# A change to a kernel

A Trainium2 kernel in raw Bass. Each change is traced through the code before it is run; then its result is given, and at the end why.

## The inputs

The reference program's inputs, by name, type and shape:

~~~text
x: float32 [4, 256, 256]
fside_BxSxS_0: float32 [4, 256, 256]
cond_512: float32 [4, 64]
L0_cond_w: float32 [256]
L0_cond_u: float32 [256]
L0_attn_W: float32 [256, 256]
L0_attn_g1: float32 [16]
L0_attn_g2: float32 [16]
L0_attn_g3: float32 [16]
L0_cond2_w: float32 [256]
L0_cond2_u: float32 [256]
L0_ffn_weight: bfloat16 [256, 256]
L0_ffn_bias: bfloat16 [256]
L1_cond_w: float32 [256]
L1_cond_u: float32 [256]
L1_attn_w_q: float32 [256, 256]
L1_attn_w_k: float32 [256, 256]
L1_attn_w_v: float32 [256, 256]
L1_attn_w_o: float32 [256, 256]
L1_cond2_w: float32 [256]
L1_cond2_u: float32 [256]
L1_ffn_w1: float32 [1024, 256]
L1_ffn_w2: float32 [256, 1024]
~~~

## The kernel

This version passes the check below. Parts that the changes do not touch are left out, as marked.

~~~python
from contextlib import ExitStack
import numpy as np
import concourse.bass as bass
from concourse import mybir
ALU = mybir.AluOpType
ACT = mybir.ActivationFunctionType
AX = mybir.AxisListType.X
F32 = mybir.dt.float32
BF16 = mybir.dt.bfloat16
F16 = mybir.dt.float16
UP = 1024.0
FP8 = mybir.dt.float8e4
P = 128
B, T, C = 4, 256, 256
HALF = C // P
TT = T // P
SEG = HALF * T
N = B * SEG
H, D = 16, 16
SLOT = 32
CH = 4
PAIRS = H // 2
LAYERS = 4
HID = 4 * C
EXP30 = float(np.exp(np.float32(30.0)))
ROUND = 12582912.0
EPS_RMS = float(np.finfo(np.float32).eps)
EPS_Q8 = 1e-6
EPS_BIT = 1e-5
BLOCKED = -1e30
QSCALE = float(D) ** -0.5
LOADS = ["ld_k0", "ld_k1", "ld_k2", "ld_k3", "ld_x0", "ld_x1", "ld_x2", "ld_x3", "ld_vec", "ld_cond",
         "ld_ident", "ld_gains", "ld_gcol", "ld_attn0", "ld_ffn0", "ld_attn1", "ld_rope", "ld_w1", "ld_w2"]
STEPS = [
    "cond_sum", "cond_tanh", "decay_exp", "ek_raw", "ekv_done", "decay_ready", "decay_edge", "prep_done",
    "pool_chain", "dve_chain", "act_chain", "pads_set",
    "m_done", "mv_done", "scan_done", "den_early", "num_early", "mid_added0", "mid_added1", "mid_added2", "back_added0", "back_added1",
    "back_added2", "ln_done", "rec_done", "gate_ready",
    "tanh_done", "a_done", "x_done",
    "proj0_done", "sq0_done", "ss0_done", "rs0_done", "k0_done", "v0_done", "ktr0_done", "kT0_done", "qT0_done",
    "gains_done", "ln_bias","qk0_done", "e0_done", "sums_done", "pv0_done", "y0_done", "ytr0_done", "yT0_done",
    "out0_done", "vcols_done", "rows0_done", "turned0_done",
    "amax_done", "w8max_done", "w8bc_done", "w8_done", "xmax_done", "xbc_done", "xq8_done", "ffn0_done", "y8_done",
    "qkproj_done", "vproj_done", "v_ones", "rope_done", "qkp_done", "padq_done", "v1_done", "qtr_done", "qTb_done", "ktr_done",
    "kT1_done", "kTb_done", "mx_mm_done", "negmax_done", "qre_done", "qT1_done", "s1_done", "e1_done",
    "pv1_done", "rows1_done", "turned1_done", "y1_done", "ytr1_done", "yT1_done", "out1_done",
    "wabs_done", "wsum_done", "wscale_done", "wround_done", "wq_done", "tok_done", "x3_done", "xqb_done",
    "xqtr_done", "xqT_done", "hid_done", "relu_done", "rowscale_done", "sqr_done", "hq_done", "hqtr_done",
    "hqT_done", "ffn1_done", "res_done", "stored0", "stored1",
]
def build(nc, xT_d, kT_d, vec_d, cond_d, gains_d, gcol_d, attn0_d, ffn0_d, bias0_d, attn1_d, w1_d, w2_d,
          ident_d, rope_d, out_d):
    ctx = ExitStack()
    with ctx:
        def sb(name, shape, dt=F32):
            return ctx.enter_context(nc.sbuf_tensor(name, shape, dt))
        S = {n: ctx.enter_context(nc.semaphore(n)) for n in LOADS + STEPS}
        xT = sb("xT", [P, N])
        kT = sb("kT", [P, N])
        sg = sb("sg", [P, N])
        ek = sb("ek", [P, N])
        vf = sb("vf", [P, N])
        ekv = sb("ekv", [P, N])
        G = [sb(f"G{l}", [P, N]) for l in range(LAYERS)]
        RING = 3
        DT = [sb(f"DT{i}", [P, SEG + 8]) for i in range(2)]
        mid = sb("mid", [P, RING, 2, SEG])
        fwd = sb("fwd", [P, RING, 2, SEG])
        bwd = sb("bwd", [P, RING, 2, SEG])
        halfs = sb("halfs", [P, 2 * CH * T])
# ... lines 71 to 81 left out
        ones = sb("ones", [P, P])
# ... lines 83 to 111 left out
        wsc = cond[:, 2, 16:24]
# ... lines 113 to 120 left out
        bfv = halfs[:].bitcast(BF16).rearrange("p (n c t) -> p n c t", n=4, c=CH)
        qTb = [bfv[:, 0], bfv[:, 1]]
        kTb = [bfv[:, 2], bfv[:, 3]]
# ... lines 124 to 144 stand in the diff
        hqT = [kT[:, HID + i * HID // 2:HID + (i + 1) * HID // 2].bitcast(BF16) for i in range(2)]
        PS = ctx.enter_context(nc.psum_tensor("PS", [P, 4, 512], F32))
        PM = ctx.enter_context(nc.psum_tensor("PM", [P, 2, 512], F32))
        PO = ctx.enter_context(nc.psum_tensor("PO", [P, 2, 512], F32))
        def seg(b, lo=0, n=SEG):
            return slice(b * SEG + lo, b * SEG + lo + n)
        def wkv_at(n):
            return n // B, n % B, n % RING
        EARLY = 2
        WKV0 = {4 * i: EARLY + i for i in range(PAIRS)}
        WKV1 = {-18: 10, -12: 11, -6: 12, -2: 13, 2: 14, 5: 15}
        def steps0(p, lag):
            return [n for at, n in WKV0.items() if at + lag == p]
        def steps1(p, lag):
# ... lines 159 to 164 stand in the diff
            return vt[:, buf, row, :]
# ... lines 166 to 171 stand in the diff
        AT_K = (-13, -9, 3, 11)
        TILES = B * TT
# ... lines 174 to 192 left out
        def due(slots, p):
            return [i for i, at in enumerate(slots) if at == p]
# ... lines 195 to 198 left out
        def _(sp):
            for b in range(B):
                sp.dma_start(kT[:, seg(b)], kT_d[:, seg(b)]).then_inc(S[f"ld_k{b}"], 16)
                if b == 0:
                    sp.dma_start(cond[:], cond_d.partition_broadcast(P)).then_inc(S["ld_cond"], 16)
                    sp.dma_start(vec[:], vec_d).then_inc(S["ld_vec"], 16)
            for b in range(B):
                sp.dma_start(xT[:, seg(b)], xT_d[:, seg(b)]).then_inc(S[f"ld_x{b}"], 16)
            sp.dma_start(w0[:], attn0_d).then_inc(S["ld_attn0"], 16)
            sp.dma_start(ident[:], ident_d).then_inc(S["ld_ident"], 16)
            sp.dma_start(gains[:], gains_d.partition_broadcast(P)).then_inc(S["ld_gains"], 16)
            sp.dma_start(gcol[:], gcol_d).then_inc(S["ld_gcol"], 16)
# ... lines 211 to 222 stand in the diff
            for i in range(2):
                sp.wait_ge(S[f"stored{i}"], 16 * B * TT // 2)
        @block.gpsimd
        def _(pool):
            count = [0]
            def link(ins):
                count[0] += 1
                ins.then_inc(S["pool_chain"], 1)
                pool.wait_ge(S["pool_chain"], count[0])
            def wkv(n):
# ... lines 233 to 242 stand in the diff
                    pool.wait_ge(S["pv0_done"], CH * (b - 1))
                nc.gpsimd.tensor_tensor(vt[:, b % 2, :, 0:D], kp[:, b % 2, 0:TT * H, 0:D],
                                        gains[:, 2, None, :].broadcast_to([P, TT * H, D]),
                                        ALU.mult).then_inc(S["v0_done"], 1)
            nc.gpsimd.memset(lnmin[:], 2.0 ** -60).then_inc(S["ln_bias"], 1)
            nc.gpsimd.memset(epsc[:], EPS_RMS).then_inc(S["pads_set"], 1)
            for i in range(2):
                nc.gpsimd.memset(DT[i][:, 0:SEG + 1:T], 0.0).then_inc(S["decay_edge"], 1)
            pool.wait_ge(S["cond_tanh"], 1)
            nc.gpsimd.tensor_scalar(fb[:], cth[:], 0.05, 0.45, ALU.mult, ALU.add).then_inc(S["decay_ready"], 1)
            link(nc.gpsimd.tensor_scalar(dtf[:], cth[:], 0.25, 0.75, ALU.mult, ALU.add))
            pool.wait_ge(S["decay_exp"], 2)
            for l in range(LAYERS):
                nc.gpsimd.tensor_tensor(dec[:, l], dw[:, l, None, :].broadcast_to([P, B, HALF]),
                                        dtf[:, :, None].broadcast_to([P, B, HALF]),
                                        ALU.mult).then_inc(S["decay_ready"], 1)
            nc.gpsimd.memset(kp[:, 0], 0.0).then_inc(S["pads_set"], 1)
            nc.gpsimd.memset(kp[:, 1], 0.0).then_inc(S["pads_set"], 1)
            nc.gpsimd.memset(ones[:], 1.0).then_inc(S["pads_set"], 1)
# ... lines 262 to 292 left out
        def _(act):
            nc.scalar.preload_act_table_set("exp_and_others")
            def tanh(s, b):
                if s == 0:
                    act.wait_ge(S[f"ld_x{b}"], 16)
                else:
                    act.wait_ge(S["x_done"], B * (s - 1) + b + 1)
# ... lines 300 to 303 left out
                if s == 3:
                    act.wait_ge(S["vproj_done"], b + 1)
# ... lines 306 to 317 stand in the diff
                if n >= 2:
                    act.wait_ge(S["scan_done"], 4 * (n - 1))
                nc.scalar.activation(DT[n % 2][:, 0:SEG].rearrange("p (h t) -> p h t", t=T)[:, :, 1:T],
                                     dec[:, l, b, :, None].broadcast_to([P, HALF, T - 1]),
                                     ACT.Copy).then_inc(S["prep_done"], 1)
            def wkv(n):
                l, b, r = wkv_at(n)
                if n < EARLY:
                    act.wait_ge(S["den_early"], n + 1)
                else:
                    act.wait_ge(S[f"back_added{r}"], added(n))
                nc.scalar.activation(fwd[:, r, 0], fwd[:, r, 0], ACT.Ln, bias=lnmin[:]).then_inc(S["ln_done"], 1)
                act.wait_ge(S["ln_done"], n + 1)
                nc.scalar.activation(fwd[:, r, 0], fwd[:, r, 0], ACT.Exp, scale=-1.0).then_inc(S["rec_done"], 1)
            for b in range(B):
                act.wait_ge(S[f"ld_k{b}"], 16)
                nc.scalar.activation(ek[:, seg(b)], kT[:, seg(b)], ACT.Exp).then_inc(S["ek_raw"], 1)
                if b == 0:
                    act.wait_ge(S["ld_vec"], 16)
                    nc.scalar.activation(ew[:], vec[:, 0], ACT.Exp).then_inc(S["decay_exp"], 1)
                    act.wait_ge(S["decay_exp"], 1)
                    nc.scalar.activation(dw[:], ew[:], ACT.Exp, scale=-1.0).then_inc(S["decay_exp"], 1)
                    act.wait_ge(S["cond_sum"], 1)
                    nc.scalar.activation(cth[:], csum[:], ACT.Tanh, scale=0.5).then_inc(S["cond_tanh"], 1)
# ... lines 342 to 350 left out
            def rms(b):
# ... lines 352 to 354 left out
                act.wait_ge(S["pads_set"], 2)
                nc.scalar.activation(sq, PM[:, 0, :], ACT.Square).then_inc(S["sq0_done"], 1)
# ... lines 357 to 359 left out
                act.wait_ge(S["pads_set"], 3)
                nc.scalar.activation(rs[:], ss[:], ACT.Ln, scale=1.0 / D, bias=epsc[:]).then_inc(S["rs0_done"], 1)
                act.wait_ge(S["rs0_done"], 2 * b + 1)
                nc.scalar.activation(rs[:], rs[:], ACT.Exp, scale=-0.5).then_inc(S["rs0_done"], 1)
            def kT_copy(b):
# ... lines 365 to 368 left out
                nc.scalar.activation(khigh[b % 2], rows, ACT.Copy).then_inc(S["kT0_done"], 1)
                nc.scalar.activation(qhigh[b % 2], rows, ACT.Copy, scale=gq[:]).then_inc(S["kT0_done"], 1)
            def yT_copy(b, turned, used, done):
# ... lines 372 to 374 left out
                nc.scalar.activation(yT[:], PM[:, 1, :].rearrange("p (h t) -> p h t", h=HALF),
                                     ACT.Copy).then_inc(S[done], 1)
            def rows_copy(q, ready, used, done):
                act.wait_ge(S[ready], q + 1)
# ... lines 379 to 390 stand in the diff
                    prepare(n)
                if p < B * PAIRS:
# ... lines 393 to 395 left out
                    if p % 2 == 0:
                        nc.scalar.activation(E[:, p % 4], PS[:, 2 * (p % 2):2 * (p % 2) + 2, :], ACT.Exp,
                                             bias=negc[:], scale=escale[:]).then_inc(S["e0_done"], 1)
                    else:
# ... lines 400 to 402 left out
                        for i in range(2):
                            for v in range(TT):
                                nc.scalar.activation(E[:, p % 4, i, v * T:(v + 1) * T], PS[:, 2 + i, v * T:(v + 1) * T],
                                                     ACT.Exp, bias=negc[:], scale=escale[:],
                                                     accum_out=rsum[:, q % 2, 2 + i, v:v + 1]).then_inc(S["e0_done"], 1)
# ... lines 408 to 419 left out
            for b in range(B):
                act.wait_ge(S["ffn0_done"], b + 1)
                nc.scalar.activation(y8[:, b], PS[:, b, :], ACT.Copy, scale=sc8[:, 5:6]).then_inc(S["y8_done"], 1)
                if b >= 1:
                    tanh(2, b - 1)
# ... lines 425 to 435 stand in the diff
                    act.wait_ge(S["ffn1_done"], t - 1)
                nc.scalar.activation(hqT[t % 2], PO[:, 0, :].bitcast(BF16), ACT.Copy,
                                     bias=-128.0).then_inc(S["hqT_done"], 1)
            def square(t):
# ... lines 440 to 444 left out
                nc.scalar.activation(hsq[t], hrelu[t], ACT.Square).then_inc(S["sqr_done"], 1)
            def x3_copy(b):
                act.wait_ge(S["tok_done"], b + 1)
                nc.scalar.activation(x3tok[b], PM[:, 1, :].rearrange("p (u c) -> p u c", u=TT),
                                     ACT.Copy).then_inc(S["x3_done"], 1)
            for p in SLOTS1:
# ... lines 451 to 467 left out
                if 0 <= p < B * PAIRS:
                    if p >= 4:
                        act.wait_ge(S["pv1_done"], (p - 4) // 2 + 1)
                    for i in range(2):
                        act.wait_ge(S["s1_done"], 2 * p + i + 1)
                        nc.scalar.activation(E[:, p % 4, i, 0:384], PS[:, i, 0:384], ACT.Exp,
                                             scale=QSCALE).then_inc(S["e1_done"], 1)
                if p % 2 == 0 and 0 <= p // 2 - 2 < B * CH:
                    rows_copy(p // 2 - 2, "pv1_done", "turned1_done", "rows1_done")
                for bb in due(AT_V, p):
# ... lines 478 to 482 left out
                    nc.scalar.activation(vt[:, bb % 3, :, 0:D], PM[:, 0, :].rearrange("p (h d) -> p h d", d=D),
                                         ACT.Copy).then_inc(S["v1_done"], 1)
                for bb in due(AT_Q, p):
# ... lines 486 to 488 left out
                    nc.scalar.activation(qTb[bb % 2], PM[:].rearrange("p k (c t) -> p (k c) t", t=T),
                                         ACT.Copy).then_inc(S["qTb_done"], 1)
                for bb in due(AT_K, p):
# ... lines 492 to 496 left out
                    nc.scalar.activation(kTb[bb % 2], PM[:].rearrange("p k (c t) -> p (k c) t", t=T),
                                         ACT.Copy).then_inc(S["kTb_done"], 1)
                    nc.scalar.activation(kT1[bb % 3][:], PM[:].rearrange("p k (c t) -> p (k c) t", t=T),
                                         ACT.Copy).then_inc(S["kT1_done"], 1)
                if j == 5 and 0 <= b + 1 < B:
                    bb = b + 1
                    act.wait_ge(S["qre_done"], bb + 1)
                    if bb >= 2:
# ... lines 505 to 512 stand in the diff
            def link(ins):
                count[0] += 1
                ins.then_inc(S["dve_chain"], 1)
                dve.wait_ge(S["dve_chain"], count[0])
            def gate(n):
                l, b, r = wkv_at(n)
                dve.wait_ge(S["rec_done"], n + 1)
                if n < EARLY:
                    dve.wait_ge(S["num_early"], n + 1)
                nc.vector.scalar_tensor_tensor(G[l][:, seg(b)], fwd[:, r, 0], 1e8, fwd[:, r, 1], ALU.min,
                                               ALU.mult).then_inc(S["gate_ready"], 1)
            def inputs(n):
                l, b, r = wkv_at(n)
                if l == 0:
                    dve.wait_ge(S["ek_raw"], b + 1)
                    dve.wait_ge(S["decay_ready"], 1)
                    link(nc.vector.tensor_scalar(vf[:, seg(b)], kT[:, seg(b)], fb[:, b:b + 1], None, ALU.mult))
                    link(nc.vector.tensor_scalar(ek[:, seg(b)], ek[:, seg(b)], EXP30, None, ALU.min))
# ... lines 531 to 540 stand in the diff
            def ahead(n, i):
                l, b, r = wkv_at(n)
                src = (ek, ekv)[i]
                nc.vector.tensor_tensor_scan(fwd[:, r, i], DT[n % 2][:, 0:SEG], src[:, seg(b)], 0.0, ALU.mult,
                                             ALU.add).then_inc(S["scan_done"], 1)
# ... lines 546 to 560 stand in the diff
                for n in steps(p, 1):
                    for i in range(2):
                        ahead(n, i)
# ... lines 564 to 566 left out
            def gated(s, b):
                dve.wait_ge(S["tanh_done"], B * s + b + 1)
                dve.wait_ge(S["gate_ready"], B * s + b + 1)
                nc.vector.scalar_tensor_tensor(sg[:, seg(b)], sg[:, seg(b)], 1.0, G[s][:, seg(b)], ALU.add,
                                               ALU.mult).then_inc(S["a_done"], 1)
            def normed(b):
                dve.wait_ge(S["sq0_done"], b + 1)
                nc.vector.tensor_reduce(ss[:], sq.rearrange("p (h d) -> p h d", d=D), AX, ALU.add).then_inc(S["ss0_done"], 1)
                dve.wait_ge(S["rs0_done"], 2 * b + 2)
                dve.wait_ge(S["pads_set"], 3)
# ... lines 577 to 585 left out
            def low_parts(b):
                dve.wait_ge(S["kT0_done"], 2 * b + 2)
                rows = PM[:].rearrange("p k (c t) -> p (k c) t", t=T)
                nc.vector.scalar_tensor_tensor(khl[b % 2], khigh[b % 2], gcol[:, 2:3], rows, ALU.mult,
                                               ALU.add).then_inc(S["qT0_done"], 1)
                nc.vector.scalar_tensor_tensor(qlow[b % 2], rows, gq[:], qhigh[b % 2], ALU.mult,
                                               ALU.subtract).then_inc(S["qT0_done"], 1)
            def residual(done, n, s, b):
                dve.wait_ge(S[done], n)
                nc.vector.tensor_tensor(xT[:, seg(b)], PM[:, 1, :], xT[:, seg(b)], ALU.add).then_inc(S["x_done"], 1)
            dve.wait_ge(S["ld_cond"], 16)
            nc.vector.tensor_reduce(csum[:], cond[:], AX, ALU.add).then_inc(S["cond_sum"], 1)
# ... lines 598 to 614 left out
            link(nc.vector.reciprocal(gq[:], gmax[:]))
            link(nc.vector.tensor_scalar(gq[:], gq[:], gcol[:, 0:1], gcol[:, 1:2], ALU.mult, ALU.mult))
            nc.vector.tensor_scalar(gains[:, 2], gains[:, 2], 1 / UP, None, ALU.mult).then_inc(S["gains_done"], 1)
# ... lines 618 to 621 left out
            summed(1, 0, "den_early")
            ahead(1, 1)
            behind(1, 1)
# ... lines 625 to 630 stand in the diff
                ins = nc.vector.tensor_reduce(rsum[:, q % 2, 0:2, :],
                                              E[:, p % 4].rearrange("p i (v t) -> p i v t", v=TT), AX, ALU.add)
                ins.then_inc(S["sums_done"], 1)
            def v_over_sums(q):
# ... lines 635 to 637 left out
                link(nc.vector.reciprocal(rrec[:, q % 4], rsum[:, q % 2]))
# ... lines 639 to 641 left out
                nc.vector.tensor_tensor(rows[:, :, :, D:2 * D], rows[:, :, :, 0:D],
                                        rrec[:, q % 4].rearrange("p g v -> p v g")[:, :, :, None]
                                        .broadcast_to([P, TT, 4, D]), ALU.mult).then_inc(S["vcols_done"], 1)
            def group_out(q):
# ... lines 646 to 655 left out
                nc.vector.tensor_tensor(ytok[:, :, c * 64:(c + 1) * 64].rearrange("p u (g d) -> p u g d", g=4),
                                        rows[:, :, :, D:2 * D], ytmp[:], ALU.add).then_inc(S["y0_done"], 1)
            def gated_max(b):
                gated(1, b)
                dve.wait_ge(S["a_done"], B + b + 1)
                link(nc.vector.tensor_reduce(pm[:, b:b + 1], sg[:, seg(b)], AX, ALU.max, apply_absolute_value=True))
            def weight8():
                dve.wait_ge(S["w8bc_done"], 1)
                link(nc.vector.tensor_reduce(sc8[:, 2:3], PM[:, 0, 0:P], AX, ALU.max))
                link(nc.vector.tensor_scalar(sc8[:, 2:3], sc8[:, 2:3], EPS_Q8, None, ALU.max))
                link(nc.vector.reciprocal(sc8[:, 6:7], sc8[:, 2:3]))
                nc.vector.tensor_scalar(w8q[:], w8[:], sc8[:, 6:7], None, ALU.mult,
# ... lines 668 to 673 stand in the diff
                    weight8()
                if B * PAIRS + 5 <= p < 2 * B + B * PAIRS:
# ... lines 676 to 691 left out
                if p == 2:
# ... lines 693 to 695 left out
                    nc.vector.tensor_reduce(sc8[:, 0:1], w8[:].rearrange("p h c -> p (h c)"), AX, ALU.max,
                                            apply_absolute_value=True).then_inc(S["w8max_done"], 1)
            gated_max(B - 1)
            nc.vector.tensor_reduce(sc8[:, 1:2], pm[:], AX, ALU.max).then_inc(S["xmax_done"], 1)
# ... lines 700 to 704 left out
            for b in range(B):
                nc.vector.tensor_scalar(xq8[:, seg(b)], sg[:, seg(b)], sc8[:, 7:8], None,
                                        ALU.mult, saturate=False).then_inc(S["xq8_done"], 1)
            for b in range(B):
# ... lines 709 to 712 left out
                nc.vector.tensor_tensor(xT[:, seg(b)], xT[:, seg(b)], y8[:, b], ALU.add).then_inc(S["x_done"], 1)
                if 1 <= b <= 2:
                    gated(2, b - 1)
            def rotary(b, u):
# ... lines 717 to 726 left out
                nc.vector.tensor_tensor(rot2[u][:, :, hd:D], ps[:, :, 0:hd],
                                        rope[:, u, 1, None, hd:D].broadcast_to([P, rows, hd]),
                                        ALU.mult).then_inc(S["rope_done"], 1)
                dve.wait_ge(S["rope_done"], TT * b + u + 1)
                dve.wait_ge(S["padq_done"], b + 1)
                for n in range(2):
                    nc.vector.tensor_tensor(kp[:, b % 2, (n * TT + u) * H:(n * TT + u + 1) * H, 0:D],
                                            rot1[u][:, n * H:(n + 1) * H, :], rot2[u][:, n * H:(n + 1) * H, :],
                                            ALU.add).then_inc(S["qkp_done"], 1)
            def negmax(n):
# ... lines 737 to 740 left out
                for u, (lo, hi) in enumerate(((0, P), (P, 3 * P))):
                    at0 = max_bank(n)
                    nc.vector.tensor_reduce(kp[:, b % 2, u * H + 2 * j:u * H + 2 * j + 2, D], PS[:, at0:at0 + 2, lo:hi], AX,
                                            ALU.max, negate=True).then_inc(S["negmax_done"], 1)
            def heads_out(q):
# ... lines 746 to 748 left out
                link(nc.vector.reciprocal(rrec[:, q % 4].rearrange("p g u -> p u g"), rows[:, :, :, D]))
                if b >= 1 and c == 0:
                    dve.wait_ge(S["ytr1_done"], b)
                nc.vector.tensor_tensor(ytok[:, :, c * 64:(c + 1) * 64].rearrange("p u (g d) -> p u g d", g=4),
# ... lines 753 to 774 stand in the diff
                    dve.wait_ge(S["xqtr_done"], b - 1)
                dve.wait_ge(S["tok_done"], b + 1)
                a = PM[:, 0, :].rearrange("p (u c) -> p u c", u=TT)
                link(nc.vector.tensor_reduce(f[:, 0], a, AX, ALU.max, apply_absolute_value=True))
                link(nc.vector.tensor_scalar(f[:, 1], f[:, 0], EPS_BIT, None, ALU.max))
# ... lines 780 to 788 stand in the diff
            def xqT_copy(b):
                dve.wait_ge(S["xqtr_done"], b + 1)
                nc.vector.tensor_copy(xqT[b].rearrange("p u k t -> p (u k t)"),
                                      PM[:, 0, 0:SEG // 2].bitcast(BF16)).then_inc(S["xqT_done"], 1)
            def relu(t):
# ... lines 794 to 801 left out
                nc.vector.tensor_scalar(hrelu[t], PS[:, at0:at0 + 2, :], 0.0, None, ALU.max,
                                        ALU.max, accum_out=f[:, 6, u:u + 1]).then_inc(S["relu_done"], 1)
# ... lines 804 to 812 left out
            def hidden_q(t):
# ... lines 814 to 817 left out
                nc.vector.tensor_scalar(hqb[t % 4], hsq[t], fs[:, b, 10, u:u + 1], 128.0, ALU.mult,
                                        ALU.add).then_inc(S["hq_done"], 1)
            def final(t):
                b, u = divmod(t, TT)
                dve.wait_ge(S["ffn1_done"], t + 1)
                dve.wait_ge(S["x3_done"], b + 1)
                if t >= 2:
                    dve.wait_ge(S[f"stored{t % 2}"], 16 * (t // 2))
                nc.vector.scalar_tensor_tensor(otile[:, t % 2], PO[:, 1, u * C:(u + 1) * C], fs[:, b, 11, u:u + 1], x3tok[b][:, u],
                                               ALU.mult, ALU.add).then_inc(S["res_done"], 1)
# ... lines 828 to 830 left out
            for p in SLOTS1:
# ... lines 832 to 846 left out
                for t in due(HIDDEN_Q, p):
                    hidden_q(t)
                for t in due(FINAL, p):
# ... lines 850 to 852 left out
                for bb in due(AT_QK, p):
                    if bb == 0:
# ... lines 855 to 870 stand in the diff
        @block.tensor
        def _(pe):
            def project0(b):
# ... lines 874 to 876 left out
                else:
                    pe.wait_ge(S["qT0_done"], 2 * b)
# ... lines 879 to 883 left out
            def turn(b, first, done, wait):
# ... lines 885 to 891 left out
                ins.then_inc(S[done], 1)
            def scores0(p):
                b, j = divmod(p, PAIRS)
                c = j // 2
                if j == 0:
                    pe.wait_ge(S["qT0_done"], 2 * b + 2)
# ... lines 898 to 918 left out
            def turn_rows(q, ready, done):
# ... lines 920 to 923 left out
                ins.then_inc(S[done], 1)
            def turn_y(b, done, wait):
# ... lines 926 to 931 left out
                ins.then_inc(S[done], 1)
            def project_out(w, ready, n, done):
                pe.wait_ge(S[ready], n)
                for o in range(HALF):
                    for k in range(HALF):
                        ins = nc.tensor.matmul(PM[:, 1, o * T:(o + 1) * T], w[:, k, o * P:(o + 1) * P], yT[:, k, :],
                                               start=(k == 0), stop=(k == HALF - 1))
                ins.then_inc(S[done], 1)
# ... lines 940 to 944 left out
            turn(0, 0, "ktr0_done", [("k0_done", 1)])
            for p in range(SLOTS0):
# ... lines 947 to 952 stand in the diff
                    values0((p - 3) // 2)
                if j == 1 and b + 1 < B:
                    project0(b + 1)
                if j == 4 and b + 1 < B:
                    turn(b + 1, 0, "ktr0_done", [("k0_done", b + 2)] + ([("x_done", b - 1)] if b >= 2 else []))
                if j == 6 and 1 <= b <= B:
                    turn_y(b - 1, "ytr0_done", [("y0_done", CH * b), ("qT0_done", 2 * min(b + 2, B))])
                if j == 7 and 1 <= b <= B:
                    project_out(w0[:, 1], "yT0_done", b, "out0_done")
                if p == (B - 1) * PAIRS:
                    pe.wait_ge(S["qT0_done"], 2 * B)
# ... lines 964 to 980 left out
            def project_qk(b):
# ... lines 982 to 986 left out
                if b >= 2:
                    pe.wait_ge(S["qT1_done"], b - 1)
# ... lines 989 to 1058 left out
            def token_rows(b):
                pe.wait_ge(S["a_done"], 3 * B + b + 1)
                pe.wait_ge(S["x_done"], 2 * B + b + 1)
                pe.wait_ge(S["qT1_done"], min(b + 3, B))
                pe.wait_ge(S["wscale_done"], 1)
                if b >= 1:
                    pe.wait_ge(S["xqT_done"], b)
                    pe.wait_ge(S["x3_done"], b)
# ... lines 1067 to 1071 left out
                ins.then_inc(S["tok_done"], 1)
            def turn_x(b):
                pe.wait_ge(S["xqb_done"], b + 1)
# ... lines 1075 to 1080 left out
            def hidden(t):
                b, u = divmod(t, TT)
                pe.wait_ge(S["xqT_done"], b + 1)
                pe.wait_ge(S["wq_done"], 2)
# ... lines 1085 to 1109 left out
            def down(t):
# ... lines 1111 to 1116 left out
                for k in range(HID // P):
                    ins = nc.tensor.matmul(PO[:, 1, u * C:(u + 1) * C], hqT[t % 2][:, k * P:(k + 1) * P], w2q[:, k * C:(k + 1) * C],
                                           start=(k == 0), stop=(k == HID // P - 1))
                ins.then_inc(S["ffn1_done"], 1)
            for p in SLOTS1:
                b, j = p // PAIRS, p % PAIRS
                if 0 <= p < B * PAIRS:
# ... lines 1124 to 1135 stand in the diff
                    values1((p - 3) // 2)
                for bb in due(AT_QK, p):
                    project_qk(bb)
                for bb in due(AT_V, p):
                    project_v(bb)
                for bb in due(AT_Q, p):
                    turn(bb, 0, "qtr_done", [("qkp_done", 2 * TT * (bb + 1)), ("padq_done", bb + 1), ("v1_done", bb + 1)])
                for bb in due(AT_K, p):
# ... lines 1144 to 1150 stand in the diff
                                             ("qT1_done", min(bb + 3, B))] + ([("x3_done", bb)] if bb >= 1 else []))
                for bb in due(PROJ_OUT1, p):
                    project_out(w1a[:, :, 3, :], "yT1_done", bb + 1, "out1_done")
                for bb in due(TOKENS, p):
                    token_rows(bb)
                for bb in due(TURN_X, p):
                    turn_x(bb)
                for t in due(HIDDEN, p):
# ... lines 1159 to 1172 left out
    both = np.stack([np.concatenate([cos, cos], 1), np.concatenate([-sin, sin], 1)], 1)
# ... lines 1174 to 1209 left out
~~~

## The check

Each version is built for the chip and then run in the instruction-level simulator with its race detector on. The run must end, and the outputs must be finite and agree with the reference within bounds. A version can fail by a data race, a semaphore race, a deadlock, NaN or inf, wrong values, a read of memory that it has not written, or a refusal by the build. The simulator fills memory that was never written with NaN and refuses most reads of bytes that still belong to an earlier tile. The race detector takes semaphore waits and drains, with what follows from them, as order. Queue order serves between TensorE's matmuls and transposes, except in the row-tile case below; on another engine it does not order a compute instruction's write after an earlier compute instruction's read, whatever the distance. It also counts as data races, when nothing orders them, two engines on one PSUM bank and 32-partition quadrant, reads included; two matmuls from different row tiles of one tiling mode into one bank and quadrant; and two Pool instructions in which different Q7 cores both read or both write the same 16 partitions, the cores being counted from each operand's start partition. A wait on an engine's compute instruction covers its earlier compute instructions. Most reads of SBUF or PSUM bytes last written under another tensor's name are refused, padding included.

## Change 1, to the kernel above

~~~diff
--- before.py
+++ after.py
@@ -124,21 +124,21 @@
         rot1 = [G[1][:, i * SEG:(i + 1) * SEG].rearrange("p (h d) -> p h d", d=D) for i in range(2)]
         rot2 = [G[1][:, (2 + i) * SEG:(3 + i) * SEG].rearrange("p (h d) -> p h d", d=D) for i in range(2)]
         w1a = G[0][:, :].rearrange("p (h n c) -> p h n c", h=HALF, n=4)
-        otile = mid[:, 2, 0, :].rearrange("p (i c) -> p i c", i=2)
+        otile = ek[:, 0:SEG].rearrange("p (i c) -> p i c", i=2)
         xq8 = E[:, 0, 0, :].bitcast(FP8)
         y8 = E[:, 1, :, :].rearrange("p r c -> p (r c)").bitcast(BF16).rearrange("p (b c) -> p b c", b=B)
-        w1f = ek[:, :]
-        w2f = ekv[:, :]
-        w1q = vf[:, 0:N // 2].bitcast(BF16)
-        w2q = vf[:, N // 2:N].bitcast(BF16)
+        w1f = G[3][:, :]
+        w2f = halfs[:, :]
+        w1q = mid[:, 2].rearrange("p n c -> p (n c)").bitcast(BF16)
+        w2q = bwd[:, 2].rearrange("p n c -> p (n c)").bitcast(BF16)
         x3tok = [G[2][:, i * SEG:(i + 1) * SEG].rearrange("p (u c) -> p u c", u=TT) for i in range(B)]
-        xrnd = [fwd[:, 0, i, :].rearrange("p (u c) -> p u c", u=TT) for i in range(2)]
-        xqb = [mid[:, 0, i, 0:SEG // 2].bitcast(BF16).rearrange("p (u c) -> p u c", u=TT) for i in range(2)]
-        xqT = [bwd[:, 0, i // 2, (i % 2) * SEG // 2:(i % 2 + 1) * SEG // 2].bitcast(BF16)
+        xrnd = G[1][:, 0:SEG].rearrange("p (u c) -> p u c", u=TT)
+        xqb = [G[1][:, (2 + i) * SEG // 2:(3 + i) * SEG // 2].bitcast(BF16).rearrange("p (u c) -> p u c", u=TT) for i in range(2)]
+        xqT = [G[1][:, (4 + i) * SEG // 2:(5 + i) * SEG // 2].bitcast(BF16)
                .rearrange("p (u k t) -> p u k t", u=TT, k=HALF) for i in range(B)]
         hrelu = [fwd[:, 1 + i % 2].rearrange("p n c -> p (n c)") for i in range(6)] \
-            + [bwd[:, 1 + i].rearrange("p n c -> p (n c)") for i in range(2)]
-        hsq = [bwd[:, 1 + i % 2].rearrange("p n c -> p (n c)") for i in range(4)] \
+            + [bwd[:, 1].rearrange("p n c -> p (n c)"), ekv[:, 0:HID]]
+        hsq = [vf[:, i % 2 * HID:(i % 2 + 1) * HID] for i in range(4)] \
             + [E[:, i].rearrange("p n c -> p (n c)") for i in range(4)]
         hqb = [kT[:, i * HID // 2:(i + 1) * HID // 2].bitcast(BF16) for i in range(2)] \
             + [TP[1][:, 2 * i:2 * i + 2, :].rearrange("p c t -> p (c t)").bitcast(BF16) for i in range(2)]
@@ -159,6 +159,8 @@
             return [n for at, n in WKV1.items() if at + lag == p]
         def exps(slots):
             return (slots + 1) // 2 + slots // 2 * 2 * TT
+        def pair_at(n):
+            return n % 2
         def added(n):
             return 16 * len([m for m in range(EARLY, n + 1) if m % RING == n % RING])
         def vt_col(buf, row):
@@ -166,6 +168,10 @@
         def head_rows(c, g):
             return 4 * c + g
         SLOTS0 = B * PAIRS + 9
+        WEIGHT_ABS = (1, 3)
+        WEIGHT_SUM = 5
+        WEIGHT_ROUND = (9, 17)
+        CLAMP = (6, 8)
         AT_QK = (-16, -12, 0, 8)
         AT_V = (-15, -11, 1, 9)
         AT_Q = (-14, -10, 2, 10)
@@ -211,12 +217,10 @@
             sp.dma_start(w8[:], ffn0_d).then_inc(S["ld_ffn0"], 16)
             sp.dma_start(bias8[:], bias0_d).then_inc(S["ld_ffn0"], 16)
             sp.dma_start(rope[:], rope_d).then_inc(S["ld_rope"], 16)
+            sp.dma_start(w1f, w1_d).then_inc(S["ld_w1"], 16)
+            sp.dma_start(w2f, w2_d).then_inc(S["ld_w2"], 16)
             sp.wait_ge(S["a_done"], B)
             sp.dma_start(w1a, attn1_d).then_inc(S["ld_attn1"], 16)
-            sp.wait_ge(S["scan_done"], 4 * LAYERS * B)
-            sp.wait_ge(S["m_done"], LAYERS * B)
-            sp.dma_start(w1f, w1_d).then_inc(S["ld_w1"], 16)
-            sp.dma_start(w2f, w2_d).then_inc(S["ld_w2"], 16)
             for t in range(B * TT):
                 sp.wait_ge(S["res_done"], t + 1)
                 sp.dma_start(out_d[t * P:(t + 1) * P, :], otile[:, t % 2, :]).then_inc(S[f"stored{t % 2}"], 16)
@@ -233,10 +237,10 @@
                 l, b, r = wkv_at(n)
                 pool.wait_ge(S["mv_done"], n + 1)
                 pool.wait_ge(S["scan_done"], 4 * n + 2)
-                nc.gpsimd.dma_start(fwd[:, r], mid[:, r], accum_op=ALU.add).then_inc(S[f"mid_added{r}"], 16)
+                nc.gpsimd.dma_start(fwd[:, r], mid[:, pair_at(n)], accum_op=ALU.add).then_inc(S[f"mid_added{r}"], 16)
                 pool.wait_ge(S[f"mid_added{r}"], added(n))
                 pool.wait_ge(S["scan_done"], 4 * n + 4)
-                nc.gpsimd.dma_start(fwd[:, r], bwd[:, r], accum_op=ALU.add).then_inc(S[f"back_added{r}"], 16)
+                nc.gpsimd.dma_start(fwd[:, r], bwd[:, pair_at(n)], accum_op=ALU.add).then_inc(S[f"back_added{r}"], 16)
             def v_rows(b):
                 pool.wait_ge(S["k0_done"], b + 1)
                 if b >= 2:
@@ -306,12 +310,12 @@
                 nc.scalar.activation(sg[:, seg(b)], xT[:, seg(b)], ACT.Tanh, scale=0.5).then_inc(S["tanh_done"], 1)
             def prepare(n):
                 l, b, r = wkv_at(n)
-                if RING <= n < RING + EARLY:
-                    act.wait_ge(S["den_early"], n - RING + 1)
-                elif n >= RING + EARLY:
-                    act.wait_ge(S[f"mid_added{r}"], added(n - RING))
+                if 2 <= n < 2 + EARLY:
+                    act.wait_ge(S["den_early"], n - 1)
+                elif n >= 2 + EARLY:
+                    act.wait_ge(S[f"mid_added{(n - 2) % RING}"], added(n - 2))
                 for h in range(HALF):
-                    nc.scalar.activation(mid[:, r, 0, h * T:(h + 1) * T], kT[:, seg(b, h * T, T)], ACT.Exp,
+                    nc.scalar.activation(mid[:, pair_at(n), 0, h * T:(h + 1) * T], kT[:, seg(b, h * T, T)], ACT.Exp,
                                          bias=vec[:, 1, l, h:h + 1]).then_inc(S["prep_done"], 1)
                 if n == 0:
                     act.wait_ge(S["decay_ready"], 1 + LAYERS)
@@ -379,12 +383,27 @@
                 if q >= 2:
                     act.wait_ge(S[used], q - 1)
                 nc.scalar.activation(yc[:, q % 2], PO[:, q % 2, 0:T], ACT.Copy).then_inc(S[done], 1)
+            def weight_abs(n):
+                act.wait_ge(S[f"ld_w{n + 1}"], 16)
+                nc.scalar.activation(G[2][:, :], (w1f, w2f)[n], ACT.Abs,
+                                     accum_out=wsc[:, n:n + 1]).then_inc(S["wabs_done"], 1)
+            def weight_round(n):
+                act.wait_ge(S["wscale_done"], 1)
+                w, q = ((w1f, w1q), (w2f, w2q))[n]
+                nc.scalar.activation(w, w, ACT.Copy, scale=wsc[:, 4 + n:5 + n],
+                                     bias=ROUND).then_inc(S["wround_done"], 1)
+                act.wait_ge(S["wround_done"], 2 * n + 1)
+                nc.scalar.activation(q, w, ACT.Copy, bias=-ROUND).then_inc(S["wround_done"], 1)
             rms(0)
             wkv(1)
             act.wait_ge(S["gains_done"], 1)
             kT_copy(0)
             for p in range(SLOTS0):
                 b, j = divmod(p, PAIRS)
+                for n in due(WEIGHT_ABS, p):
+                    weight_abs(n)
+                for n in due(WEIGHT_ROUND, p):
+                    weight_round(n)
                 for n in steps0(p, 6):
                     wkv(n)
                 for n in steps0(p, -1):
@@ -425,11 +444,6 @@
             tanh(2, B - 1)
             prepare(min(WKV1.values()))
             nc.scalar.preload_act_table_set("natural_log_exp_and_others")
-            def weight_round(n):
-                act.wait_ge(S["wscale_done"], 1)
-                w = (w1f, w2f)[n]
-                nc.scalar.activation(w, w, ACT.Copy, scale=wsc[:, 4 + n:5 + n],
-                                     bias=ROUND).then_inc(S["wround_done"], 1)
             def hqT_copy(t):
                 act.wait_ge(S["hqtr_done"], t + 1)
                 if t >= 2:
@@ -505,8 +519,6 @@
                         act.wait_ge(S["s1_done"], 2 * PAIRS * (bb - 1))
                     nc.scalar.activation(qT1[bb % 2][:, :, :], PM[:].rearrange("p k (c t) -> p (k c) t", t=T),
                                          ACT.Copy).then_inc(S["qT1_done"], 1)
-                if p in (16, 18):
-                    weight_round((p - 16) // 2)
         @block.vector
         def _(dve):
             count = [0]
@@ -531,10 +543,11 @@
                     nc.vector.tensor_tensor(ekv[:, seg(b)], ek[:, seg(b)], vf[:, seg(b)],
                                             ALU.mult).then_inc(S["ekv_done"], 1)
                 dve.wait_ge(S["prep_done"], 3 * (n + 1))
-                nc.vector.scalar_tensor_tensor(mid[:, r, 0], mid[:, r, 0], EXP30, ek[:, seg(b)], ALU.min,
+                m = mid[:, pair_at(n)]
+                nc.vector.scalar_tensor_tensor(m[:, 0], m[:, 0], EXP30, ek[:, seg(b)], ALU.min,
                                                ALU.subtract).then_inc(S["m_done"], 1)
                 dve.wait_ge(S["m_done"], n + 1)
-                nc.vector.tensor_tensor(mid[:, r, 1], mid[:, r, 0], vf[:, seg(b)], ALU.mult).then_inc(S["mv_done"], 1)
+                nc.vector.tensor_tensor(m[:, 1], m[:, 0], vf[:, seg(b)], ALU.mult).then_inc(S["mv_done"], 1)
                 if n >= RING:
                     dve.wait_ge(S["gate_ready"], n + 1 - RING)
                 dve.wait_ge(S["ekv_done"], b + 1)
@@ -546,15 +559,17 @@
             def behind(n, i):
                 l, b, r = wkv_at(n)
                 src = (ek, ekv)[i]
-                nc.vector.tensor_tensor_scan(bwd[:, r, i][:, ::-1], DT[n % 2][:, 1:SEG + 1][:, ::-1],
+                if n >= 2 + EARLY:
+                    dve.wait_ge(S[f"back_added{(n - 2) % RING}"], added(n - 2))
+                nc.vector.tensor_tensor_scan(bwd[:, pair_at(n), i][:, ::-1], DT[n % 2][:, 1:SEG + 1][:, ::-1],
                                              src[:, seg(b)][:, ::-1], 0.0, ALU.mult,
                                              ALU.add).then_inc(S["scan_done"], 1)
             def summed(n, i, done):
                 r = n % RING
                 dve.wait_ge(S["scan_done"], 4 * n + 2 + 2 * i)
-                link(nc.vector.tensor_tensor(fwd[:, r, i], fwd[:, r, i], bwd[:, r, i], ALU.add))
+                link(nc.vector.tensor_tensor(fwd[:, r, i], fwd[:, r, i], bwd[:, pair_at(n), i], ALU.add))
                 dve.wait_ge(S["mv_done"], n + 1)
-                nc.vector.tensor_tensor(fwd[:, r, i], fwd[:, r, i], mid[:, r, i], ALU.add).then_inc(S[done], 1)
+                nc.vector.tensor_tensor(fwd[:, r, i], fwd[:, r, i], mid[:, pair_at(n), i], ALU.add).then_inc(S[done], 1)
             def wkv(steps, p):
                 for n in steps(p, 0):
                     inputs(n)
@@ -625,6 +640,11 @@
             low_parts(0)
             summed(1, 1, "num_early")
             gate(1)
+            def weight_scale():
+                dve.wait_ge(S["wsum_done"], 1)
+                link(nc.vector.tensor_scalar(wsc[:, 2:4], PM[:, 1, 0:2], 1.0 / (HID * C), EPS_BIT, ALU.mult,
+                                             ALU.max))
+                nc.vector.reciprocal(wsc[:, 4:6], wsc[:, 2:4]).then_inc(S["wscale_done"], 1)
             def sums(p):
                 q = p // 2
                 dve.wait_ge(S["e0_done"], exps(p + 1))
@@ -668,6 +688,8 @@
                                         saturate=False).then_inc(S["w8_done"], 1)
             for p in range(SLOTS0):
                 b, j = divmod(p, PAIRS)
+                if p == WEIGHT_SUM + 1:
+                    weight_scale()
                 if j == 6 and b + 1 < B:
                     low_parts(b + 1)
                 if p == (B - 1) * PAIRS + 1:
@@ -753,22 +775,10 @@
                                         rows[:, :, :, 0:D],
                                         rrec[:, q % 4].rearrange("p g u -> p u g")[:, :, :, None]
                                         .broadcast_to([P, TT, 4, D]), ALU.mult).then_inc(S["y1_done"], 1)
-            def weight_abs():
-                dve.wait_ge(S["ld_w1"], 16)
-                link(nc.vector.tensor_reduce(wsc[:, 0:1], w1f, AX, ALU.add, apply_absolute_value=True))
-                dve.wait_ge(S["ld_w2"], 16)
-                nc.vector.tensor_reduce(wsc[:, 1:2], w2f, AX, ALU.add,
-                                        apply_absolute_value=True).then_inc(S["wabs_done"], 1)
-            def weight_scale():
-                dve.wait_ge(S["wsum_done"], 1)
-                link(nc.vector.tensor_scalar(wsc[:, 2:4], PM[:, 0, 0:2], 1.0 / (HID * C), EPS_BIT, ALU.mult,
-                                             ALU.max))
-                nc.vector.reciprocal(wsc[:, 4:6], wsc[:, 2:4]).then_inc(S["wscale_done"], 1)
             def weight_ternary(n):
-                w, q = ((w1f, w1q), (w2f, w2q))[n]
-                dve.wait_ge(S["wround_done"], n + 1)
-                link(nc.vector.tensor_scalar(q, w, -ROUND, 1.0, ALU.add, ALU.min))
-                nc.vector.tensor_scalar(q, q, -1.0, None, ALU.max).then_inc(S["wq_done"], 1)
+                q = (w1q, w2q)[n]
+                dve.wait_ge(S["wround_done"], 2 * (n + 1))
+                nc.vector.tensor_scalar(q, q, 1.0, -1.0, ALU.min, ALU.max).then_inc(S["wq_done"], 1)
             def quantise(b):
                 f = fs[:, b]
                 if b >= 2:
@@ -780,9 +790,9 @@
                 link(nc.vector.reciprocal(f[:, 2], f[:, 1]))
                 link(nc.vector.tensor_scalar(f[:, 3], f[:, 2], 127.0, None, ALU.mult))
                 for u in range(TT):
-                    link(nc.vector.tensor_scalar(xrnd[b % 2][:, u], a[:, u], f[:, 3, u:u + 1], ROUND, ALU.mult,
+                    link(nc.vector.tensor_scalar(xrnd[:, u], a[:, u], f[:, 3, u:u + 1], ROUND, ALU.mult,
                                                  ALU.add))
-                nc.vector.tensor_scalar(xqb[b % 2], xrnd[b % 2], -ROUND, 127.0, ALU.add,
+                nc.vector.tensor_scalar(xqb[b % 2], xrnd, -ROUND, 127.0, ALU.add,
                                         ALU.min).then_inc(S["xqb_done"], 1)
                 link(nc.vector.tensor_scalar(f[:, 4], f[:, 1], wsc[:, 2:3], 1.0 / 127.0, ALU.mult, ALU.mult))
                 link(nc.vector.tensor_tensor(f[:, 5], f[:, 4], f[:, 4], ALU.mult))
@@ -855,16 +865,12 @@
                         dve.wait_ge(S["ld_rope"], 16)
                     for u in range(TT):
                         rotary(bb, u)
-                if p == 12:
-                    weight_abs()
-                if p == 15:
-                    weight_scale()
                 if 0 <= p + LEAD < B * PAIRS:
                     negmax(p + LEAD)
                 if p <= B * PAIRS and p % 2 == 0 and p >= 6:
                     heads_out(p // 2 - 3)
-                if p in (18, 20):
-                    weight_ternary((p - 18) // 2)
+                for n in due(CLAMP, p):
+                    weight_ternary(n)
                 for n in steps1(p, 7):
                     gate(n)
                 wkv(steps1, p)
@@ -947,6 +953,14 @@
                 b, j = divmod(p, PAIRS)
                 if p < B * PAIRS:
                     scores0(p)
+                if p == WEIGHT_SUM:
+                    pe.wait_ge(S["wabs_done"], 2)
+                    pe.wait_ge(S["pads_set"], 4)
+                    pe.wait_ge(S["qT0_done"], 2 * (b + 1))
+                    if b >= 2:
+                        pe.wait_ge(S["x_done"], b - 1)
+                    nc.tensor.matmul(PM[:, 1, 0:2], ones[:], wsc[:, 0:2], start=True, stop=True)\
+                        .then_inc(S["wsum_done"], 1)
                 if p % 2 == 1 and 0 <= (p - 5) // 2 < B * CH:
                     turn_rows((p - 5) // 2, "rows0_done", "turned0_done")
                 if p % 2 == 1 and 0 <= (p - 3) // 2 < B * CH:
@@ -1124,12 +1138,6 @@
                     scores1(p)
                 if 0 <= p + LEAD < B * PAIRS:
                     maxima(p + LEAD)
-                if p == 15:
-                    pe.wait_ge(S["wabs_done"], 1)
-                    pe.wait_ge(S["pads_set"], 4)
-                    pe.wait_ge(S["qT1_done"], B - 1)
-                    nc.tensor.matmul(PM[:, 0, 0:2], ones[:], wsc[:, 0:2], start=True, stop=True)\
-                        .then_inc(S["wsum_done"], 1)
                 if p % 2 == 1 and 0 <= (p - 5) // 2 < B * CH:
                     turn_rows((p - 5) // 2, "rows1_done", "turned1_done")
                 if p % 2 == 1 and 0 <= (p - 3) // 2 < B * CH:
@@ -1144,7 +1152,6 @@
                     turn(bb, TT * H, "ktr_done", [("qTb_done", bb + 1)])
                 if j == 5 and 0 <= b + 1 < B:
                     turn(b + 1, 0, "qre_done", [("negmax_done", 2 * PAIRS * (b + 2)), ("kT1_done", min(b + 3, B))]
-                         + ([("wscale_done", 1)] if b >= 2 else [])
                          + ([("x_done", 2 * B + b - 1), ("xqT_done", b - 1), ("x3_done", b - 1)] if b >= 2 else []))
                 for bb in due(TURN_Y1, p):
                     turn_y(bb, "ytr1_done", [("y1_done", CH * (bb + 1)), ("kT1_done", min(bb + 4, B)),
~~~

### Trace

1. The diff, hunk by hunk.
- Aliases: `otile` moves to `ek`, `w1f` to `G[3]`, `w2f` to `halfs`, `w1q` to `mid[:, 2]`, `w2q` to `bwd[:, 2]`. `xrnd`, `xqb` and `xqT` move to `G[1]`, `hrelu[7]` to `ekv` and `hsq[0..3]` to `vf`.
- `pair_at(n) = n % 2` and slot constants 1, 3, 5, 9, 17, 6, 8.
- SP: the w1/w2 loads come early, and the waits on `scan_done` and `m_done` go.
- Pool: the accumulating DMAs read `mid` and `bwd` by pair.
- ACT `prepare`: ring distance 2; new `weight_abs`; `weight_round` in two passes; the old rounding goes.
- DVE: `inputs`, `behind` and `summed` by pair; `weight_scale` reads `PM[:, 1, 0:2]` at p = 6; `weight_ternary` is one clamp; `xrnd` is single.
- PE: the `ones` matmul moves from `PM[:, 0, 0:2]` in SLOTS1 at p = 15 to `PM[:, 1, 0:2]` in SLOTS0 at p = 5; one `wscale_done` wait leaves `qre_done`.

2. Sizes. SEG = 512, N = 2048, HID = 1024. `mid[:, 2]` is 1024 fp32, so 2048 bf16, which fits `w1q`; `bwd[:, 2]` fits `w2q` alike. `G[1]` takes `xrnd` 0:512, `xqb` 512:1024 and four `xqT` from 1024 to 2048, with no overlap. `vf` 0:2048 takes both `hsq` halves. No new tensor is allocated.

3. Do the pairs hold in `mid`? `prepare(2)` writes `mid[:, 0]` and waits `den_early` 1, n = 3 waits 2, and n = 4 waits `mid_added2` at added(2) = 16. The readers of `mid[:, 0, 0]` for n = 0 are `inputs(0)` and `summed(0, 0)`; the latter increments `den_early`. Row 1 of `mid[:, 0]` is rewritten by `inputs(2)` on DVE. Its last reader for n = 0 is `summed(0, 1)`, which increments `num_early`, and `gate(0)` waits `num_early` 1. At n = 15, `prepare` waits `mid_added1` at added(13) = 16 * 4 = 64 (n = 4, 7, 10, 13). That is the full count for n = 13, so its DMA read has ended.

4. Does `bwd` hold? `behind(4, i)` waits `back_added2` at 16, the completion of n = 2's second DMA, which read `bwd[:, 0]`. `behind(2)` and `behind(3)` have no such wait, because n = 0 and 1 were summed by DVE itself. The link on the first add waits on the DVE instruction that reads `bwd`, which closes the write after read.

5. Early loads. `w1f` lies in `G[3]`, which gates n = 12 to 15 write. Those run in SLOTS1, since WKV0 ends at n = 9. ACT's rounding passes at p = 9 and 17 precede the `rec_done` of n = 12 in ACT order, and `gate` waits that count, so they are covered. `halfs` is printed only through `bfv`; whether `khigh`, `khl`, `qhigh` or `qlow` live there stands in lines left out, so nothing is claimed.

6. `weight_abs`. Legal for ScalarE: SBUF input, SBUF output, `accum_out` into a [P, 1] column. Scratch `G[2]` is first gated at n = 8, after a `rec_done` issued later on ACT. `wsc` lies in `cond`, whose reader `csum` ended before `cond_sum`, and ACT waited for that. The two calls add 2 to `wabs_done`, and PE waits 2. `pads_set` 4 is the `ones` memset, so the operands are written.

7. The new matmul's target. Who else uses PM around p = 5? PE order, by the printed loop:
- p = 1: `project0(1)`.
- p = 4 (b = 0, j = 4): `turn(1, 0, "ktr0_done", ...)`.
- p = 5 (b = 0, j = 5): `scores0(5)`, then the new matmul into `PM[:, 1, 0:2]`.

The turn's product is read over both banks. `low_parts` has `rows = PM[:].rearrange("p k (c t) -> p (k c) t", t=T)`, and `kT_copy` copies `rows` into `khigh` and `qhigh` with increments of `kT0_done`. At p = 5, PM therefore holds batch 1's transposed rows, columns 0:2 of bank 1 included.

8. Does the matmul wait for those readers? Its line is `pe.wait_ge(S["qT0_done"], 2 * (b + 1))`, with b = 0: value 2. Each `low_parts` adds 2, so `low_parts(0)`, run before the loop, already satisfies it. Batch 1's readers end at `qT0_done` = 4. For comparison, `turn_y` at p = 14 (b = 1) waits `2 * min(b + 2, B)` = 6, which is `low_parts(2)`, after `turn(2)` at p = 12. That wait names the batch then in PM; the new one names the batch before it.

9. Can another wait close it? `wabs_done` 2 comes from ACT at the head of p = 3. `scores0` waits are partly hidden, but `PS` is reused every two slots, so slot 5 needs the exponentials of slot 3. `kT_copy(1)` needs the transposition that PE issues at p = 4. The `x_done` wait is skipped as b < 2. Nothing printed between `turn(1)` and the matmul names `kT0_done` 4 or `qT0_done` 4. ACT's exact slot for `kT_copy(1)` is left out, yet it cannot complete before that turn, and PE has no printed wait for it afterwards.

10. Could DVE's side rescue it? At p = 6 DVE runs `weight_scale()` first, which waits `wsum_done` 1, and only then `low_parts(1)`. So `low_parts(1)` is ordered after the matmul and reads two columns of weight sums in place of transposed rows, on every schedule. `khigh` and `qhigh` on ACT read the same bank with no order against the PE write. The Trainium skill's PSUM page states that TensorE writing while ScalarE reads one bank and quadrant is a collision, and that the hardware does not arbitrate. That pair is a data race, and the overwritten columns are a value fault as well.

11. Remaining places. `weight_round(n)` waits its first pass, `wround_done` 2n + 1, before the second reads `w`; `weight_ternary(n)` waits 2(n + 1), counts 2 and 4. The in-place clamp on `q` is one instruction. ACT issues rounding 0 at p = 9 while DVE's clamps are at `CLAMP = (6, 8)`. If those belong to SLOTS1, where the `due(CLAMP, p)` line stands, they come later, and no cycle forms. For `xrnd`, batch b + 1 writes after `xqb` of batch b read it, and the links on `f[:, 4]` and `f[:, 5]` wait later DVE instructions, which covers that read.

12. Weighing. The ring and weight moves close on printed waits, save the hidden content of `halfs`. The sum matmul at p = 5 does not: it writes PM bank 1 between the batch 1 transposition and its readers, behind a wait one batch too low. The unordered PE write against ACT's `kT_copy(1)` read should be met first, before any output is compared. The wrong values from `low_parts(1)` stand behind it. The forecast is a reported data race on PM.

Verdict before the run: it fails with a data race (chance of passing: 4 in 100).

### Result

The version failed with a data race.

~~~text
PsumBankConflict: PSUM bank conflict (core 0): Activation READ(PM) and the earlier PE WRITE(PM) both use PSUM bank 5, partitions 0-31, and nothing orders them: the earlier instruction is PE instruction #81 and engine Activation is only synchronized with PE instructions through #80.
Prior Instruction I-2226 :  PE Matmult wait:S[qT0_done]>=2 out=[dt.float32@PM_set+512:[[1024, 128], [1, 2]]] in=[dt.float32@cond_set+144:[[256, 128], [1, 2]], dt.float32@ones_set:[[128, 128], [1, 128]]] start_tensor_calc=True stop_tensor_calc=True tile_size=(128, 128) tile_position=(0, 0)  update:S[wsum_done]++1
Current Instruction I-334 : ACT Activation wait:S[ktr0_done]>=2 out=[dt.float16@TP1_set+1024:[[2048, 128], [1, 1024]]] in=[dt.float32@PM_set:[[1024, 128], [1, 1024]], 0, 1, 0] func=ActivationFunctionType.Copy  update:S[kT0_done]++1
~~~

## Trying a fix

Steps 7 to 10 found it: PE #81, I-2226, waits qT0_done>=2, while Activation's I-334 waits ktr0_done>=2 and is only synchronized with PE through #80. The sum must precede the j == 4 turn, and that turn must await weight_scale. Raising the wait to 4 would deadlock.

~~~diff
--- before.py
+++ after.py
@@ -170,5 +170,5 @@
         SLOTS0 = B * PAIRS + 9
         WEIGHT_ABS = (1, 3)
-        WEIGHT_SUM = 5
+        WEIGHT_SUM = 3
         WEIGHT_ROUND = (9, 17)
         CLAMP = (6, 8)
@@ -969,5 +969,6 @@
                     project0(b + 1)
                 if j == 4 and b + 1 < B:
-                    turn(b + 1, 0, "ktr0_done", [("k0_done", b + 2)] + ([("x_done", b - 1)] if b >= 2 else []))
+                    turn(b + 1, 0, "ktr0_done", [("k0_done", b + 2), ("wscale_done", 1)]
+                         + ([("x_done", b - 1)] if b >= 2 else []))
                 if j == 6 and 1 <= b <= B:
                     turn_y(b - 1, "ytr0_done", [("y0_done", CH * b), ("qT0_done", 2 * min(b + 2, B))])
~~~

At p = 3 bank 1 has lost its batch 0 readers, as qT0_done 2 shows, and the turn at p = 4 waits until DVE has read both sums. ACT reaches its second absolute sum at the head of p = 3 and DVE scales at the head of p = 4, so no cycle shows. The risks are project0(1), which likely writes bank 0 only, and a second fault in left-out lines on the moved buffers. Passing is more likely than not. Chance of passing: 77 in 100.

The patched version passed the check.

The pass bears out both lines together, not each alone, and agrees with the guess at left-out lines that `project0(1)` leaves bank 1 alone, without proving it. The sum need not precede the `j == 4` turn in every design: it could also follow `low_parts(1)`, if `weight_scale()` moved behind that call and the next writer of bank 1 waited for it. The patched version was not run on a chip. It cures the fault. The new wait is needed at p = 4 only and already met at later turns. It gives up two slots of room for the weight loads and absolute sums, and ties `turn(1)` to them.

## Why change 1 failed

The rule comes from the check and the Trainium skill's PSUM page: a TensorE write and a ScalarE read of one bank and quadrant need an order, whichever comes first. Before the change the sum ran in `PM[:, 0, 0:2]` behind `qT1_done`, and the later `qre_done` turn waited `wscale_done`.

On a chip. A chip is harmed too, since `low_parts(1)` is ordered after the matmul and reads sums in place of columns; if the TensorE write and the ScalarE read also meet in the bank at the same time, that page has colliding reads mostly return wrong data with status 1004.

The trace in hindsight. Steps 7 to 10 decided it and hold. Recounted: `added(13)` = 64, `qT0_done` 6 for `turn_y` at p = 14, and PM bank 1 as the target all hold.

The second fault, sums in place of columns in `low_parts(1)`, is absent from the patched version: the matmul comes before `turn(1)`, and the turn waits until `weight_scale()` has read them. Step 5 left open where the high and low parts live; the message puts one ACT output in `TP1`, not `halfs`, and does not print the others. The `PS` reuse in step 9 and ACT's slot for `kT_copy(1)` rested on left-out lines, without affecting the finding.

To carry over. When a matmul into a shared PSUM bank is moved to another loop slot, work out which batch occupies the bank at that slot, and check that the matmul's waits, counted with that slot's own b and with what follows from them, cover every reader of that batch. Then check that the bank's next writer waits for the reader of the matmul's own result.
